# First version of the DLRM interaction and top tower: gathered and one-hot embedding lookups, grams packed four samples per matmul, three dense layers, hand-placed semaphores over five engines

A Trainium2 kernel in raw Bass, reviewed for correctness before it was run.

## The reference

~~~python
import numpy as np
import jax
import jax.numpy as jnp
def _softmax(x, axis=-1):
    return jax.nn.softmax(x, axis=axis)
def _gelu(x):
    return jax.nn.gelu(x, approximate=True)
def _silu(x):
    return jax.nn.silu(x)
def _sigmoid(x):
    return jax.nn.sigmoid(x)
def _layernorm(x, axis=-1, eps=1e-05):
    m = jnp.mean(x, axis=axis, keepdims=True)
    v = jnp.var(x, axis=axis, keepdims=True)
    return (x - m) / jnp.sqrt(v + eps)
def _scatter_add(tgt, idx, src, axis=0):
    return tgt.at[idx].add(src)
def _segment_sum(src, seg, n):
    return jax.ops.segment_sum(src, seg, n)
kernel_name = 'mk_dlrm_tower_d1_rec_r8_9054e4'
def setup_inputs(seed: int=0):
    np.random.seed(seed)
    _w = jnp.asarray
    def _rec_inputs():
        import jax
        import jax.numpy as jnp
        _tk = jax.random.key(seed)
        ids = jnp.stack([jax.random.randint(jax.random.fold_in(_tk, 200 + f), (2048,), 0, v, jnp.int32) for f, v in enumerate([125000, 1250, 1250, 1000, 1250, 12500, 1000, 12500, 1250, 1000, 1000, 1000, 1000, 1000, 1000, 1250, 12500, 1250, 1250, 12500, 12500, 1000, 1250, 1000, 1250, 12500])], axis=1)
        tbl_0 = 0.05 * jax.random.normal(jax.random.fold_in(_tk, 500 + 0), (125000, 128), jnp.float32)
        tbl_1 = 0.05 * jax.random.normal(jax.random.fold_in(_tk, 500 + 1), (1250, 128), jnp.float32)
        tbl_2 = 0.05 * jax.random.normal(jax.random.fold_in(_tk, 500 + 2), (1250, 128), jnp.float32)
        tbl_3 = 0.05 * jax.random.normal(jax.random.fold_in(_tk, 500 + 3), (1000, 128), jnp.float32)
        tbl_4 = 0.05 * jax.random.normal(jax.random.fold_in(_tk, 500 + 4), (1250, 128), jnp.float32)
        tbl_5 = 0.05 * jax.random.normal(jax.random.fold_in(_tk, 500 + 5), (12500, 128), jnp.float32)
        tbl_6 = 0.05 * jax.random.normal(jax.random.fold_in(_tk, 500 + 6), (1000, 128), jnp.float32)
        tbl_7 = 0.05 * jax.random.normal(jax.random.fold_in(_tk, 500 + 7), (12500, 128), jnp.float32)
        tbl_8 = 0.05 * jax.random.normal(jax.random.fold_in(_tk, 500 + 8), (1250, 128), jnp.float32)
        tbl_9 = 0.05 * jax.random.normal(jax.random.fold_in(_tk, 500 + 9), (1000, 128), jnp.float32)
        tbl_10 = 0.05 * jax.random.normal(jax.random.fold_in(_tk, 500 + 10), (1000, 128), jnp.float32)
        tbl_11 = 0.05 * jax.random.normal(jax.random.fold_in(_tk, 500 + 11), (1000, 128), jnp.float32)
        tbl_12 = 0.05 * jax.random.normal(jax.random.fold_in(_tk, 500 + 12), (1000, 128), jnp.float32)
        tbl_13 = 0.05 * jax.random.normal(jax.random.fold_in(_tk, 500 + 13), (1000, 128), jnp.float32)
        tbl_14 = 0.05 * jax.random.normal(jax.random.fold_in(_tk, 500 + 14), (1000, 128), jnp.float32)
        tbl_15 = 0.05 * jax.random.normal(jax.random.fold_in(_tk, 500 + 15), (1250, 128), jnp.float32)
        tbl_16 = 0.05 * jax.random.normal(jax.random.fold_in(_tk, 500 + 16), (12500, 128), jnp.float32)
        tbl_17 = 0.05 * jax.random.normal(jax.random.fold_in(_tk, 500 + 17), (1250, 128), jnp.float32)
        tbl_18 = 0.05 * jax.random.normal(jax.random.fold_in(_tk, 500 + 18), (1250, 128), jnp.float32)
        tbl_19 = 0.05 * jax.random.normal(jax.random.fold_in(_tk, 500 + 19), (12500, 128), jnp.float32)
        tbl_20 = 0.05 * jax.random.normal(jax.random.fold_in(_tk, 500 + 20), (12500, 128), jnp.float32)
        tbl_21 = 0.05 * jax.random.normal(jax.random.fold_in(_tk, 500 + 21), (1000, 128), jnp.float32)
        tbl_22 = 0.05 * jax.random.normal(jax.random.fold_in(_tk, 500 + 22), (1250, 128), jnp.float32)
        tbl_23 = 0.05 * jax.random.normal(jax.random.fold_in(_tk, 500 + 23), (1000, 128), jnp.float32)
        tbl_24 = 0.05 * jax.random.normal(jax.random.fold_in(_tk, 500 + 24), (1250, 128), jnp.float32)
        tbl_25 = 0.05 * jax.random.normal(jax.random.fold_in(_tk, 500 + 25), (12500, 128), jnp.float32)
        _rk = jax.random.fold_in(_tk, 7)
        r_bottom_output = -0.000520686 + 1.00062 * jax.random.normal(jax.random.fold_in(_rk, 101), (2048, 128), jnp.float32)
        W_top1 = 0.0456912 * jax.random.normal(jax.random.fold_in(_tk, 801), (479, 512), jnp.float32)
        W_top2 = 0.0441942 * jax.random.normal(jax.random.fold_in(_tk, 802), (512, 256), jnp.float32)
        W_top3 = 0.0625 * jax.random.normal(jax.random.fold_in(_tk, 803), (256, 1), jnp.float32)
        b_top1 = jnp.zeros((512,), jnp.float32)
        b_top2 = jnp.zeros((256,), jnp.float32)
        return (r_bottom_output, ids, tbl_0, tbl_1, tbl_2, tbl_3, tbl_4, tbl_5, tbl_6, tbl_7, tbl_8, tbl_9, tbl_10, tbl_11, tbl_12, tbl_13, tbl_14, tbl_15, tbl_16, tbl_17, tbl_18, tbl_19, tbl_20, tbl_21, tbl_22, tbl_23, tbl_24, tbl_25, W_top1, b_top1, W_top2, b_top2, W_top3)
    r_bottom_output, ids, tbl_0, tbl_1, tbl_2, tbl_3, tbl_4, tbl_5, tbl_6, tbl_7, tbl_8, tbl_9, tbl_10, tbl_11, tbl_12, tbl_13, tbl_14, tbl_15, tbl_16, tbl_17, tbl_18, tbl_19, tbl_20, tbl_21, tbl_22, tbl_23, tbl_24, tbl_25, W_top1, b_top1, W_top2, b_top2, W_top3 = _rec_inputs()
    def _L0_rec_setup():
        import jax, jax.numpy as jnp
        import numpy as np
        NUM_FEATURES = 27
        _TRIU_I, _TRIU_J = np.triu_indices(NUM_FEATURES, k=1)
        key = jax.random.key(seed)
        k1, k2 = jax.random.split(key)
        bottom_output = jax.random.normal(k1, (2048, 128), dtype=jnp.float32)
        embeddings = jax.random.normal(k2, (2048, 26, 128), dtype=jnp.float32)
        return {'bottom_output': bottom_output, 'embeddings': embeddings}
    _L0_rec_all = _L0_rec_setup()
    _L0_rec_in = {k: v for k, v in _L0_rec_all.items() if k in ()}
    del _L0_rec_all
    return {'r_bottom_output': r_bottom_output, 'ids': ids, 'tbl_0': tbl_0, 'tbl_1': tbl_1, 'tbl_2': tbl_2, 'tbl_3': tbl_3, 'tbl_4': tbl_4, 'tbl_5': tbl_5, 'tbl_6': tbl_6, 'tbl_7': tbl_7, 'tbl_8': tbl_8, 'tbl_9': tbl_9, 'tbl_10': tbl_10, 'tbl_11': tbl_11, 'tbl_12': tbl_12, 'tbl_13': tbl_13, 'tbl_14': tbl_14, 'tbl_15': tbl_15, 'tbl_16': tbl_16, 'tbl_17': tbl_17, 'tbl_18': tbl_18, 'tbl_19': tbl_19, 'tbl_20': tbl_20, 'tbl_21': tbl_21, 'tbl_22': tbl_22, 'tbl_23': tbl_23, 'tbl_24': tbl_24, 'tbl_25': tbl_25, 'W_top1': W_top1, 'b_top1': b_top1, 'W_top2': W_top2, 'b_top2': b_top2, 'W_top3': W_top3}
def reference(r_bottom_output, ids, tbl_0, tbl_1, tbl_2, tbl_3, tbl_4, tbl_5, tbl_6, tbl_7, tbl_8, tbl_9, tbl_10, tbl_11, tbl_12, tbl_13, tbl_14, tbl_15, tbl_16, tbl_17, tbl_18, tbl_19, tbl_20, tbl_21, tbl_22, tbl_23, tbl_24, tbl_25, W_top1, b_top1, W_top2, b_top2, W_top3):
    import jax
    import jax.numpy as jnp
    def _L0_rec_ref(bottom_output, embeddings):
        import jax, jax.numpy as jnp
        import numpy as np
        NUM_FEATURES = 27
        _TRIU_I, _TRIU_J = np.triu_indices(NUM_FEATURES, k=1)
        all_emb = jnp.concatenate([bottom_output[:, None, :], embeddings], axis=1)
        gram = jnp.einsum('bfd,bgd->bfg', all_emb, all_emb)
        return gram[:, _TRIU_I, _TRIU_J]
    e = jnp.stack([tbl_0[ids[:, 0]], tbl_1[ids[:, 1]], tbl_2[ids[:, 2]], tbl_3[ids[:, 3]], tbl_4[ids[:, 4]], tbl_5[ids[:, 5]], tbl_6[ids[:, 6]], tbl_7[ids[:, 7]], tbl_8[ids[:, 8]], tbl_9[ids[:, 9]], tbl_10[ids[:, 10]], tbl_11[ids[:, 11]], tbl_12[ids[:, 12]], tbl_13[ids[:, 13]], tbl_14[ids[:, 14]], tbl_15[ids[:, 15]], tbl_16[ids[:, 16]], tbl_17[ids[:, 17]], tbl_18[ids[:, 18]], tbl_19[ids[:, 19]], tbl_20[ids[:, 20]], tbl_21[ids[:, 21]], tbl_22[ids[:, 22]], tbl_23[ids[:, 23]], tbl_24[ids[:, 24]], tbl_25[ids[:, 25]]], axis=1)
    z = _L0_rec_ref(r_bottom_output, e)
    z = z.reshape(z.shape[0], -1)
    h = jnp.concatenate([z, r_bottom_output], axis=1)
    h = jnp.maximum(h @ W_top1 + b_top1, 0.0)
    h = jnp.maximum(h @ W_top2 + b_top2, 0.0)
    y = h @ W_top3
    return y
_drawn_inputs = setup_inputs
def setup_inputs(seed=0):
    import zlib
    import numpy as np
    out = dict(_drawn_inputs(seed))
    spreads = {'b_top1': (0.0, 0.1), 'b_top2': (0.0, 0.1)}
    factors = {}
    for name, (base, spread) in spreads.items():
        noise = np.random.default_rng([zlib.crc32(name.encode()), seed]).standard_normal(out[name].shape)
        drawn = base * np.exp(spread * noise) if base else spread * noise
        out[name] = jnp.asarray(drawn.astype(out[name].dtype))
    for name, factor in factors.items():
        out[name] = (out[name] * factor).astype(out[name].dtype)
    return out
~~~

## The kernel

A first version; none has passed the check yet.

The kernel fetches 21 embedding tables by indirect DMA and turns the rows on TensorE. Five 1000-row tables are held in SBUF as a high and a low float32r part and are looked up by one-hot matmuls. Feature grams are formed four samples per matmul, their diagonal blocks are repacked into `pairs`, and the first dense layer consumes them through rearranged weights. Blocks of 256 samples are software-pipelined, with the dense layers of block i-1 running inside block i, and every cross-engine order is carried by counted semaphores.

~~~python
import numpy as np
import concourse.bass as bass
from concourse import mybir
from contextlib import ExitStack
P = 128
DIM = 128
TABLES = 26
BATCH = 2048
HALF = 128
BLOCK = 2 * HALF
BLOCKS = BATCH // BLOCK
TILES = BATCH // HALF
ONE_HOT_TABLES = [3, 6, 9, 10, 11]
GATHERED_TABLES = [t for t in range(TABLES) if t not in ONE_HOT_TABLES]
SLOT_FEATURE = [0] + [t + 1 for t in GATHERED_TABLES + ONE_HOT_TABLES]
FEATURES = len(SLOT_FEATURE)
SLOTS = 32
ROUNDS = 7
COLS = 4 * ROUNDS
PAIRS = FEATURES * (FEATURES - 1) // 2
N1, N2 = 512, 256
def tower(nc, x_d, ids_d, tables_d, w1_pairs_d, w1_x_d, b1_d, w2_d, b2_d, w3_d, y_d):
    f32, f32r, f16, i32 = (mybir.dt.float32, mybir.dt.float32r, mybir.dt.float16, mybir.dt.int32)
    ALU = mybir.AluOpType
    ACT = mybir.ActivationFunctionType
    GATHERED = len(GATHERED_TABLES)
    ONE_HOT = len(ONE_HOT_TABLES)
    VOCAB = tables_d[ONE_HOT_TABLES[0]].shape[0]
    CHUNKS = 8
    VP = VOCAB // CHUNKS
    HOT_BUFS = 3
    TURNED = 1 + GATHERED
    GROUPS = (TURNED + 3) // 4
    group_slots = [list(range(4 * g, min(4 * g + 4, TURNED))) for g in range(GROUPS)]
    K1 = N1 // P
    K2 = N2 // P
    SET = 32
    SETS = BLOCK // SET
    ID_BANKS = (ONE_HOT + 1) // 2
    uses, bank_uses = {}, [0, 0]
    def use(key, bank):
        uses[key] = (bank, bank_uses[bank])
        bank_uses[bank] += 1
    for h in range(2):
        for g in range(GROUPS):
            use(("turned", h, g), g % 2)
    for k in range(ONE_HOT):
        use(("hot", k), k % 2)
    ctx = ExitStack()
    with ctx:
        def sb(name, shape, dt):
            return ctx.enter_context(nc.sbuf_tensor(name, shape, dt))
        def pb(name, shape, dt=f32):
            return ctx.enter_context(nc.psum_tensor(name, shape, dt))
        def sem(name):
            return ctx.enter_context(nc.semaphore(name))
        ids_now = sb("ids_now", [P, 2, TABLES], i32)
        ids_all = sb("ids_all", [P, TILES, TABLES], i32)
        ids_hot = sb("ids_hot", [P, TILES, ONE_HOT], f16)
        rows = sb("rows", [P, 2, GATHERED, DIM], f32)
        x_rows = sb("x_rows", [P, 2, DIM], f32)
        feat = sb("feat", [P, BLOCK, SLOTS], f32)
        x_t = sb("x_t", [P, BLOCK], f32)
        pairs = sb("pairs", [P, ROUNDS, BLOCK], f32)
        table_raw = sb("table_raw", [VP, 2, CHUNKS * DIM], f32)
        table_hi = sb("table_hi", [VP, ONE_HOT, CHUNKS * DIM], f32r)
        table_lo = sb("table_lo", [VP, ONE_HOT, CHUNKS * DIM], f32r)
        row_ids_i = sb("row_ids_i", [P, CHUNKS], i32)
        row_ids = sb("row_ids", [P, CHUNKS], f32)
        ids_wide = sb("ids_wide", [VP, ONE_HOT, BLOCK], f32)
        hot = sb("hot", [VP, HOT_BUFS, CHUNKS, BLOCK], f32r)
        w1_pairs = sb("w1_pairs", [P, ROUNDS, N1], f32)
        w1_x = sb("w1_x", [P, N1], f32)
        w2 = sb("w2", [P, K1, N2], f32)
        w3 = sb("w3", [P, K2], f32)
        b1 = sb("b1", [P, K1], f32)
        b2 = sb("b2", [P, K2], f32)
        h1 = sb("h1", [P, K1, BLOCK], f32)
        h2 = sb("h2", [P, K2, BLOCK], f32)
        y_cols = sb("y_cols", [P, TILES], f32)
        y_rows = sb("y_rows", [TILES, P], f32)
        ident = sb("ident", [P, P], f32)
        ident16 = sb("ident16", [P, P], f16)
        feat_bank = [pb(f"feat_bank{n}", [P, 4, HALF]) for n in range(2)]
        gram_bank = [pb(f"gram_bank{n}", [P, 2, 512]) for n in range(2)]
        dense_bank = [pb(f"dense_bank{n}", [P, 2, BLOCK]) for n in range(2)]
        ids_all_in = sem("ids_all_in")
        ids_now_in = [sem(f"ids_now_in{h}") for h in range(2)]
        x_in = [sem(f"x_in{h}") for h in range(2)]
        gathered = [[sem(f"gathered{h}_{g}") for g in range(GROUPS)] for h in range(2)]
        weights_in = sem("weights_in")
        table_in = [sem(f"table_in{n}") for n in range(2)]
        table_hi_done = sem("table_hi_done")
        table_lo_done = sem("table_lo_done")
        pool_set = sem("pool_set")
        consts = sem("consts")
        feat_full = [sem(f"feat_full{n}") for n in range(2)]
        feat_out = [sem(f"feat_out{n}") for n in range(2)]
        wide_full = sem("wide_full")
        wide_out = sem("wide_out")
        hot_made = sem("hot_made")
        gram_full = sem("gram_full")
        pairs_act = sem("pairs_act")
        pairs_dve = sem("pairs_dve")
        x_t_done = sem("x_t_done")
        h1_full = sem("h1_full")
        h1_done = sem("h1_done")
        h2_full = sem("h2_full")
        h2_done = sem("h2_done")
        y_full = sem("y_full")
        y_done = sem("y_done")
        y_turned = sem("y_turned")
        y_ready = sem("y_ready")
        y_out = sem("y_out")
        block = ctx.enter_context(nc.Block())
        def ids_half(i, h):
            return ids_d.rearrange("(t p) f -> t p f", p=P)[bass.ds(2 * i + h, 1), :, :].rearrange("t p f -> (t p) f")
        def x_half(i, h):
            return x_d.rearrange("(t p) f -> t p f", p=P)[bass.ds(2 * i + h, 1), :, :].rearrange("t p f -> (t p) f")
        def wait_turned(eng, i, h, g):
            bank, before = uses[("turned", h, g)]
            eng.wait_ge(feat_full[bank], i * bank_uses[bank] + (before + 1))
        @block.sync
        def _(sp):
            for h in range(2):
                sp.dma_start(ids_now[:, h, :], ids_half(0, h)).then_inc(ids_now_in[h], 16)
            sp.dma_start(ids_all[:, :, :], ids_d.rearrange("(t p) f -> p t f", p=P)).then_inc(ids_all_in, 16)
            for h in range(2):
                sp.dma_start(x_rows[:, h, :], x_half(0, h)).then_inc(x_in[h], 16)
            for k, t in enumerate(ONE_HOT_TABLES):
                if k >= 2:
                    sp.wait_ge(table_lo_done, k - 1)
                sp.dma_start(table_raw[:, k % 2, :], tables_d[t].rearrange("(p c) d -> p (c d)", c=CHUNKS))\
                  .then_inc(table_in[k % 2], 16)
            sp.dma_start(w1_pairs[:, :, :], w1_pairs_d).then_inc(weights_in, 16)
            sp.dma_start(w1_x[:, :], w1_x_d).then_inc(weights_in, 16)
            sp.dma_start(w2[:, :, :], w2_d.rearrange("(k p) n -> p k n", p=P)).then_inc(weights_in, 16)
            sp.dma_start(b1[:, :], b1_d).then_inc(weights_in, 16)
            sp.dma_start(b2[:, :], b2_d).then_inc(weights_in, 16)
            sp.dma_start(w3[:, :], w3_d).then_inc(weights_in, 16)
            with sp.Fori(1, BLOCKS) as i:
                for h in range(2):
                    wait_turned(sp, i - 1, h, GROUPS - 2)
                    wait_turned(sp, i - 1, h, GROUPS - 1)
                    sp.dma_start(x_rows[:, h, :], x_half(i, h)).then_inc(x_in[h], 16)
                    sp.dma_start(ids_now[:, h, :], ids_half(i, h)).then_inc(ids_now_in[h], 16)
            sp.wait_ge(y_ready, 1)
            sp.dma_start(y_d.rearrange("(t p) o -> t (p o)", p=P), y_rows[:, :]).then_inc(y_out, 16)
            sp.wait_ge(y_out, 16)
        @block.gpsimd
        def _(pool):
            pool.memset(ident[:, :], 0.0).then_inc(pool_set, 1)
            pool.iota(row_ids_i[:, :], pattern=[[1, CHUNKS]], base=0, channel_multiplier=CHUNKS).then_inc(consts, 1)
            pool.wait_ge(pool_set, 1)
            pool.affine_select(out=ident[:, :], in_=ident[:, :], compare_op=ALU.not_equal, fill=1.0,
                               base=0, pattern=[[-1, P]], channel_multiplier=1).then_inc(consts, 1)
            def gathers(i, h, first):
                pool.wait_ge(ids_now_in[h], 16 * (i + 1))
                for g, slots in enumerate(group_slots):
                    if not first:
                        wait_turned(pool, i - 1, h, g)
                    for s in slots:
                        if s == 0:
                            continue
                        t = GATHERED_TABLES[s - 1]
                        pool.indirect_dma_start(
                            out=rows[:, h, s - 1, :], out_offset=None, in_=tables_d[t],
                            in_offset=bass.IndirectOffsetOnAxis(ap=ids_now[:, h, t:t + 1], axis=0),
                        ).then_inc(gathered[h][g], 16)
            for h in range(2):
                gathers(0, h, True)
            with pool.Fori(1, BLOCKS) as i:
                for h in range(2):
                    gathers(i, h, False)
        def group_view(bank, n):
            return feat_bank[bank][:, 0:n, :].rearrange("p f b -> p b f")
        def gram_part(which, s, j):
            v = gram_bank[which][32 * s:32 * s + 32, :, 0:16 * COLS].rearrange(
                "p k (q u c) -> p k q u c", u=4, c=COLS)
            return v[:, :, :, s, ROUNDS * j:ROUNDS * (j + 1)]
        def pairs_part(n, s, j):
            v = pairs[32 * j:32 * j + 32, :, n * SET:(n + 1) * SET].rearrange(
                "p r (k q u) -> p k q u r", k=2, u=4)
            return v[:, :, :, s, :]
        @block.scalar
        def _(act):
            for k in range(ONE_HOT):
                act.wait_ge(table_in[k % 2], 16 * (k // 2 + 1))
                act.activation(table_hi[:, k, :], table_raw[:, k % 2, :], ACT.Copy).then_inc(table_hi_done, 1)
            act.wait_ge(weights_in, 6 * 16)
            def features_out(i, key, out, in_):
                bank, before = uses[key]
                act.wait_ge(feat_full[bank], i * bank_uses[bank] + (before + 1))
                act.activation(out, in_, ACT.Copy).then_inc(feat_out[bank], 1)
            def turned_out(i, h):
                for g, slots in enumerate(group_slots):
                    if g % 2 == 0:
                        features_out(i, ("turned", h, g), feat[:, h * HALF:(h + 1) * HALF, slots[0]:slots[-1] + 1],
                                     group_view(0, len(slots)))
            def dense(i):
                for c in range(K1):
                    act.wait_ge(h1_full, i * K1 + (c + 1))
                    act.activation(h1[:, c, :], dense_bank[c % 2][:, 0, :], ACT.Relu,
                                   bias=b1[:, c:c + 1]).then_inc(h1_done, 1)
                for c in range(K2):
                    act.wait_ge(h2_full, i * K2 + (c + 1))
                    act.activation(h2[:, c, :], dense_bank[c % 2][:, 0, :], ACT.Relu,
                                   bias=b2[:, c:c + 1]).then_inc(h2_done, 1)
            def out_column(i):
                act.wait_ge(y_full, i + 1)
                act.activation(y_cols[:, bass.ds(2 * i, 2)], dense_bank[0][:, 1, 0:2], ACT.Copy).then_inc(y_done, 1)
            def body(i, first):
                turned_out(i, 0)
                if not first:
                    dense(i - 1)
                turned_out(i, 1)
                if not first:
                    out_column(i - 1)
                for k in range(0, ONE_HOT, 2):
                    features_out(i, ("hot", k), feat[:, :, TURNED + k:TURNED + k + 1],
                                 feat_bank[0][:, 0:2, :].rearrange("p f b -> p (f b)").unsqueeze(2))
                for n in range(SETS):
                    act.wait_ge(gram_full, i * SETS + (n + 1))
                    for s in range(2):
                        for j in range(4):
                            last = act.activation(pairs_part(n, s, j), gram_part(n % 2, s, j), ACT.Copy)
                    last.then_inc(pairs_act, 1)
            body(0, True)
            with act.Fori(1, BLOCKS) as i:
                body(i, False)
            dense(BLOCKS - 1)
            out_column(BLOCKS - 1)
        @block.vector
        def _(dve):
            dve.memset(feat[:, :, FEATURES:SLOTS], 0.0).then_inc(consts, 1)
            dve.wait_ge(consts, 2)
            dve.tensor_copy(row_ids[:, :], row_ids_i[:, :]).then_inc(consts, 1)
            dve.wait_ge(consts, 3)
            dve.tensor_copy(ident16[:, :], ident[:, :]).then_inc(consts, 1)
            dve.wait_ge(ids_all_in, 16)
            for k, t in enumerate(ONE_HOT_TABLES):
                dve.tensor_copy(ids_hot[:, :, k:k + 1], ids_all[:, :, t:t + 1]).then_inc(consts, 1)
            dve.wait_ge(consts, 5)
            def split_low(k):
                dve.wait_ge(table_hi_done, k + 1)
                dve.tensor_tensor(table_lo[:, k, :], table_raw[:, k % 2, :], table_hi[:, k, :].bitcast(f32),
                                  ALU.subtract).then_inc(table_lo_done, 1)
            def features_out(i, key, out, in_):
                bank, before = uses[key]
                dve.wait_ge(feat_full[bank], i * bank_uses[bank] + (before + 1))
                dve.tensor_copy(out, in_).then_inc(feat_out[bank], 1)
            def turned_out(i, h):
                for g, slots in enumerate(group_slots):
                    if g % 2 == 1:
                        features_out(i, ("turned", h, g), feat[:, h * HALF:(h + 1) * HALF, slots[0]:slots[-1] + 1],
                                     group_view(1, len(slots)))
            def ids_out(i, u):
                n = min(2, ONE_HOT - 2 * u)
                dve.wait_ge(wide_full, i * ID_BANKS + (u + 1))
                dve.tensor_copy(ids_wide[:, 2 * u:2 * u + n, :], dense_bank[u % 2][0:VP, 0:n, :]).then_inc(wide_out, 1)
            def make_hot(i, k, first):
                if k >= HOT_BUFS:
                    bank, before = uses[("hot", k - HOT_BUFS)]
                    dve.wait_ge(feat_full[bank], i * bank_uses[bank] + (before + 1))
                elif not first:
                    for last_k in (ONE_HOT - 2, ONE_HOT - 1):
                        bank, before = uses[("hot", last_k)]
                        dve.wait_ge(feat_full[bank], (i - 1) * bank_uses[bank] + (before + 1))
                for c in range(CHUNKS):
                    last = dve.tensor_scalar(hot[:, k % HOT_BUFS, c, :],
                                             ids_wide[:, k, :], row_ids[0:VP, c:c + 1], None, ALU.is_equal)
                last.then_inc(hot_made, 1)
            def body(i, first):
                for u in range(min(2, ID_BANKS)):
                    ids_out(i, u)
                turned_out(i, 0)
                for u in range(2, ID_BANKS):
                    ids_out(i, u)
                dve.wait_ge(wide_out, (i + 1) * ID_BANKS)
                for k in range(HOT_BUFS):
                    make_hot(i, k, first)
                turned_out(i, 1)
                for k in range(HOT_BUFS, ONE_HOT):
                    make_hot(i, k, first)
                for k in range(1, ONE_HOT, 2):
                    features_out(i, ("hot", k), feat[:, :, TURNED + k:TURNED + k + 1],
                                 feat_bank[1][:, 0:2, :].rearrange("p f b -> p (f b)").unsqueeze(2))
                bank, before = uses[("turned", 1, 0)]
                dve.wait_ge(feat_out[bank], i * bank_uses[bank] + (before + 1))
                if not first:
                    dve.wait_ge(h1_full, i * K1)
                dve.tensor_copy(x_t[:, :].unsqueeze(2), feat[:, :, 0:1]).then_inc(x_t_done, 1)
                for n in range(SETS):
                    dve.wait_ge(gram_full, i * SETS + (n + 1))
                    for s in range(2, 4):
                        for j in range(4):
                            last = dve.tensor_copy(pairs_part(n, s, j), gram_part(n % 2, s, j))
                    last.then_inc(pairs_dve, 1)
            for k in range(ONE_HOT):
                split_low(k)
            body(0, True)
            with dve.Fori(1, BLOCKS) as i:
                body(i, False)
            dve.wait_ge(y_turned, 1)
            dve.tensor_copy(y_rows[:, :], feat_bank[0][0:TILES, 0, :]).then_inc(y_ready, 1)
        @block.tensor
        def _(pe):
            def start_use(i, key, first):
                bank, before = uses[key]
                if not (first and before == 0):
                    pe.wait_ge(feat_out[bank], i * bank_uses[bank] + before)
                return bank
            def spread_ids(i, u):
                for n in range(min(2, ONE_HOT - 2 * u)):
                    k = 2 * u + n
                    for h in range(2):
                        mm = pe.matmul(dense_bank[u % 2][0:VP, n, h * HALF:(h + 1) * HALF],
                                       ids_hot[:, bass.ds(2 * i + h, 1), k:k + 1].rearrange("p t k -> p (t k)").to_broadcast([P, VP]),
                                       ident16[:, :], start=True, stop=True)
                mm.then_inc(wide_full, 1)
            def turn(i, h, first):
                for g, slots in enumerate(group_slots):
                    if g == 0:
                        pe.wait_ge(x_in[h], 16 * (i + 1))
                    pe.wait_ge(gathered[h][g], 16 * len([s for s in slots if s]) * (i + 1))
                    bank = start_use(i, ("turned", h, g), first)
                    for n, s in enumerate(slots):
                        src = x_rows[:, h, :] if s == 0 else rows[:, h, s - 1, :]
                        mm = pe.transpose(feat_bank[bank][:, n, :], src, ident[:, :])
                    mm.then_inc(feat_full[bank], 1)
            def one_hot(i, k, first):
                pe.wait_ge(hot_made, i * ONE_HOT + (k + 1))
                if first:
                    pe.wait_ge(table_lo_done, k + 1)
                bank = start_use(i, ("hot", k), first)
                out = feat_bank[bank][:, 0:2, :].rearrange("p f b -> p (f b)")
                n = 0
                for part in (table_hi, table_lo):
                    for c in range(CHUNKS):
                        mm = pe.matmul(out, part[:, k, c * DIM:(c + 1) * DIM], hot[:, k % HOT_BUFS, c, :],
                                       start=(n == 0), stop=(n == 2 * CHUNKS - 1))
                        n += 1
                mm.then_inc(feat_full[bank], 1)
            def products(i, n, first):
                if not (first and n < 2):
                    pe.wait_ge(pairs_act, i * SETS + (n - 1))
                    pe.wait_ge(pairs_dve, i * SETS + (n - 1))
                for q in range(SET // 4):
                    b = n * SET + 4 * q
                    mm = pe.matmul(gram_bank[n % 2][:, q // 4, (q % 4) * 4 * COLS:(q % 4 + 1) * 4 * COLS],
                                   feat[:, b:b + 4, :], feat[:, b:b + 4, 0:COLS], start=True, stop=True)
                mm.then_inc(gram_full, 1)
            def layer1(i, c):
                if c >= 2:
                    pe.wait_ge(h1_done, i * K1 + (c - 1))
                pe.matmul(dense_bank[c % 2][:, 0, :], w1_x[:, c * P:(c + 1) * P], x_t[:, :], start=True, stop=False)
                for r in range(ROUNDS):
                    mm = pe.matmul(dense_bank[c % 2][:, 0, :], w1_pairs[:, r, c * P:(c + 1) * P], pairs[:, r, :],
                                   start=False, stop=(r == ROUNDS - 1))
                mm.then_inc(h1_full, 1)
            def layer2(i, c):
                pe.wait_ge(h1_done, (i + 1) * K1)
                for k in range(K1):
                    mm = pe.matmul(dense_bank[c][:, 0, :], w2[:, k, c * P:(c + 1) * P], h1[:, k, :],
                                   start=(k == 0), stop=(k == K1 - 1))
                mm.then_inc(h2_full, 1)
            def layer3(i):
                pe.wait_ge(h2_done, (i + 1) * K2)
                for h in range(2):
                    for k in range(K2):
                        mm = pe.matmul(dense_bank[0][:, 1, h:h + 1], h2[:, k, h * HALF:(h + 1) * HALF], w3[:, k:k + 1],
                                       start=(k == 0), stop=(k == K2 - 1))
                mm.then_inc(y_full, 1)
            def dense(i):
                pe.wait_ge(x_t_done, i + 1)
                pe.wait_ge(pairs_act, (i + 1) * SETS)
                pe.wait_ge(pairs_dve, (i + 1) * SETS)
                for c in range(K1):
                    layer1(i, c)
                for c in range(K2):
                    layer2(i, c)
            def body(i, first):
                for u in range(min(2, ID_BANKS)):
                    spread_ids(i, u)
                turn(i, 0, first)
                for u in range(2, ID_BANKS):
                    pe.wait_ge(wide_out, i * ID_BANKS + (u - 1))
                    spread_ids(i, u)
                pe.wait_ge(wide_out, (i + 1) * ID_BANKS)
                if not first:
                    dense(i - 1)
                turn(i, 1, first)
                if not first:
                    layer3(i - 1)
                for k in range(ONE_HOT):
                    one_hot(i, k, first)
                for bank in range(2):
                    pe.wait_ge(feat_out[bank], (i + 1) * bank_uses[bank])
                for n in range(SETS):
                    products(i, n, first)
                if not first:
                    pe.wait_ge(y_done, i)
            pe.wait_ge(consts, 5 + ONE_HOT)
            body(0, True)
            pe.wait_ge(weights_in, 6 * 16)
            with pe.Fori(1, BLOCKS) as i:
                body(i, False)
            dense(BLOCKS - 1)
            layer3(BLOCKS - 1)
            pe.wait_ge(y_done, BLOCKS)
            pe.transpose(feat_bank[0][0:TILES, 0, :], y_cols[:, :], ident[:, :]).then_inc(y_turned, 1)
def pair_row(f, g):
    return f * FEATURES - f * (f + 1) // 2 + (g - f - 1)
def paired_weights(w1):
    out = np.zeros((P, ROUNDS, N1), w1.dtype)
    for b in range(FEATURES):
        for a in range(b):
            f, g = sorted((SLOT_FEATURE[a], SLOT_FEATURE[b]))
            out[32 * (b // ROUNDS) + a, b % ROUNDS] = w1[pair_row(f, g)]
    return out
def kernel(**inputs):
    import concourse.bacc as bacc
    from concourse.bass_utils import run_bass_kernel_spmd
    w1 = np.asarray(inputs["W_top1"])
    arrays = {
        "in_x": np.asarray(inputs["r_bottom_output"]),
        "in_ids": np.asarray(inputs["ids"]),
        "in_w1_pairs": paired_weights(w1),
        "in_w1_x": np.ascontiguousarray(w1[PAIRS:]),
        "in_b1": np.ascontiguousarray(np.asarray(inputs["b_top1"]).reshape(N1 // P, P).T),
        "in_w2": np.asarray(inputs["W_top2"]),
        "in_b2": np.ascontiguousarray(np.asarray(inputs["b_top2"]).reshape(N2 // P, P).T),
        "in_w3": np.ascontiguousarray(np.asarray(inputs["W_top3"]).reshape(N2 // P, P).T),
    }
    for t in range(TABLES):
        arrays[f"in_tbl_{t}"] = np.asarray(inputs[f"tbl_{t}"])
    nc = bacc.Bacc("TRN2", target_bir_lowering=False, num_devices=1)
    d = {n: nc.dram_tensor(n, a.shape, mybir.dt.from_np(a.dtype), kind="ExternalInput").ap() for n, a in arrays.items()}
    y = nc.dram_tensor("out_y", (BATCH, 1), mybir.dt.float32, kind="ExternalOutput").ap()
    tower(nc, d["in_x"], d["in_ids"], [d[f"in_tbl_{t}"] for t in range(TABLES)], d["in_w1_pairs"], d["in_w1_x"],
          d["in_b1"], d["in_w2"], d["in_b2"], d["in_w3"], y)
    r = run_bass_kernel_spmd(nc, [arrays], core_ids=[0])
    return r.results[0]["out_y"]
~~~

## The check

The check is the build for the chip, then a run in the instruction-level simulator with its race detector on. The run must end, and the outputs must be finite and agree with the reference within bounds. The ways it can end:

A. it passes
B. a data race: two accesses to the same memory (SBUF, PSUM or DRAM) that nothing orders, a PSUM bank conflict among them
C. a semaphore race: a wait that different increments can meet, or an increment or clear that is not ordered with a wait and can change what the wait sees
D. deadlock or hang: instructions wait on each other for ever, whether the build finds the cycle, the simulator stops, or the run times out
E. NaN or inf turns up in an output or on the way
F. wrong values: finite, but they differ from the reference by more than the check allows
G. a read of memory that was never written or still holds another tile's data, or an access out of bounds
H. the build refuses the kernel: no space, an operand or instruction that the hardware rules do not allow, or a check of the builder such as low-precision accumulation
I. the chip stops the program with an error

## The review, before the run

**Space.** SBUF comes to about 168 KiB per partition. PSUM is exactly eight banks: two `feat_bank`, two `gram_bank` of two banks each, and two `dense_bank`.

**Feature banks.** `bank_uses` is [9, 8]. PE alone raises `feat_full`. ACT alone raises `feat_out[0]` and DVE alone raises `feat_out[1]`. Per block ACT copies 6 turned groups and hot 0, 2, 4, which is 9. DVE copies 6 groups and hot 1, 3, which is 8. These match `start_use` and the waits before `products`.

**Gathers.** Each group has its own semaphore and PE waits for all its DMAs, 48, 64 or 32 counts per trip. The next gather waits on `wait_turned(pool, i - 1, h, g)`. SP reloads `ids_now` and `x_rows` only after groups 4 and 5 are turned, by which point PE has waited on every gather of that half. Safe.

**Dense banks.** `spread_ids(i, 2)` waits for `wide_out` of 3i+1. `dense` follows `wide_out` of 3(i+1), `layer3` follows `h2_done`, and the next block follows `y_done`. Every accumulation group is contiguous, so no `start` clears another open group.

**Gram banks.** Set n waits for set n-2, also across trips (8i-1 at n=0). ACT reads quadrants 0 and 1 and DVE reads 2 and 3. The Trainium skill's PSUM page says different quadrants of one bank may be accessed together.

**Hot buffers, tables, `x_t`.** `make_hot(3)` and `make_hot(4)` wait for hot 0 and 1; the next block waits for hot 3 and 4. `table_raw` is refilled after `table_lo_done` of k-1. `x_t` waits for `h1_full` of 4i. No wait cycle appears in the traced order.

**Indices and numerics.** `pair_row` is the row-major upper triangle. `pairs[32j+a, r]` holds gram(a, 7j+r), matching `paired_weights`. Slots 27 to 31 are zeroed. Ids below 1000 are exact in fp16. The high and low split keeps nearly fp32 accuracy, and the float32r operands are written by compute engines as float32r.

**The doubtful place: `consts`.** It is the only semaphore raised by two engines. Its ten increments are:
- Pool: iota, then `affine_select`.
- DVE: the `feat` memset, the `row_ids` copy, the `ident16` copy and five `ids_hot` copies.

PE's `pe.wait_ge(consts, 5 + ONE_HOT)` asks for all ten and is unambiguous. The DVE waits are partial.

- `dve.wait_ge(consts, 2)` guards `row_ids_i`. It can be met by memset + iota or by iota + affine. Both include iota if Pool finishes in order, but the set that meets the wait is not fixed, because nothing orders the memset against Pool.
- `dve.wait_ge(consts, 3)` guards `dve.tensor_copy(ident16[:, :], ident[:, :])`, which needs `affine_select`. Memset + iota + the `row_ids` copy already make 3 without it. The wait is one short: 4 would be needed. `ident` could then be read while `affine_select` writes it, and no other wait orders the two.
- `dve.wait_ge(consts, 5)` is sound for `row_ids` given DVE order, since at most 3 can arrive before that copy.

Timing probably hides the damage. The memset covers 1280 elements per partition, roughly 1.3 µs at 0.96 GHz, and Pool's three small instructions should finish earlier. Wrong values are therefore unlikely in the run itself. A detector that asks which increments can satisfy a wait should object at the first or second `consts` wait. One that drops the ambiguous edge would report a data race on `ident`, and one that credits only the observed order would pass it.

**Builder risk.** Three-dimensional matmul operands, a broadcast stationary operand at a register offset, and register-valued waits are plausible but cannot be confirmed from the text.

Least trust: the DVE waits on `consts`.

A 0.20, B 0.13, C 0.49, D 0.03, E 0.02, F 0.03, G 0.02, H 0.07, I 0.01

Forecast: C.

## The result

The version failed with a semaphore race.

~~~text
SemaphoreRace: DVE (I-732) waits for semaphore $123 consts >= 2, which can be met by DVE (I-730) (incremented it to 1), Pool (I-126) (incremented it to 2) and also by Pool (I-126) (incremented it to 2), Pool (I-128) (incremented it to 3): on hardware the wait may pass after either.
~~~

## The repair

A later version passed the same check. Against the failing version:

~~~diff
--- before.py
+++ after.py
@@ -92,8 +92,11 @@
         table_in = [sem(f"table_in{n}") for n in range(2)]
         table_hi_done = sem("table_hi_done")
         table_lo_done = sem("table_lo_done")
+        passed = [sem("passed_pool"), sem("passed_sp")]
         pool_set = sem("pool_set")
         consts = sem("consts")
+        iota_done = sem("iota_done")
+        ident_done = sem("ident_done")
         feat_full = [sem(f"feat_full{n}") for n in range(2)]
         feat_out = [sem(f"feat_out{n}") for n in range(2)]
         wide_full = sem("wide_full")
@@ -120,6 +123,7 @@
         def wait_turned(eng, i, h, g):
             bank, before = uses[("turned", h, g)]
             eng.wait_ge(feat_full[bank], i * bank_uses[bank] + (before + 1))
+            eng.sem_inc(passed[eng is nc.sync], 1)
         @block.sync
         def _(sp):
             for h in range(2):
@@ -150,12 +154,16 @@
         @block.gpsimd
         def _(pool):
             pool.memset(ident[:, :], 0.0).then_inc(pool_set, 1)
-            pool.iota(row_ids_i[:, :], pattern=[[1, CHUNKS]], base=0, channel_multiplier=CHUNKS).then_inc(consts, 1)
+            pool.iota(row_ids_i[:, :], pattern=[[1, CHUNKS]], base=0, channel_multiplier=CHUNKS).then_inc(iota_done, 1)
             pool.wait_ge(pool_set, 1)
             pool.affine_select(out=ident[:, :], in_=ident[:, :], compare_op=ALU.not_equal, fill=1.0,
-                               base=0, pattern=[[-1, P]], channel_multiplier=1).then_inc(consts, 1)
+                               base=0, pattern=[[-1, P]], channel_multiplier=1).then_inc(ident_done, 1)
             def gathers(i, h, first):
-                pool.wait_ge(ids_now_in[h], 16 * (i + 1))
+                if not first:
+                    pool.wait_ge(ids_now_in[h], 16 * (i + 1))
+                    pool.sem_inc(passed[0], 1)
+                else:
+                    pool.wait_ge(ids_now_in[h], 16)
                 for g, slots in enumerate(group_slots):
                     if not first:
                         wait_turned(pool, i - 1, h, g)
@@ -233,14 +241,14 @@
         @block.vector
         def _(dve):
             dve.memset(feat[:, :, FEATURES:SLOTS], 0.0).then_inc(consts, 1)
-            dve.wait_ge(consts, 2)
+            dve.wait_ge(iota_done, 1)
             dve.tensor_copy(row_ids[:, :], row_ids_i[:, :]).then_inc(consts, 1)
-            dve.wait_ge(consts, 3)
+            dve.wait_ge(ident_done, 1)
             dve.tensor_copy(ident16[:, :], ident[:, :]).then_inc(consts, 1)
             dve.wait_ge(ids_all_in, 16)
             for k, t in enumerate(ONE_HOT_TABLES):
                 dve.tensor_copy(ids_hot[:, :, k:k + 1], ids_all[:, :, t:t + 1]).then_inc(consts, 1)
-            dve.wait_ge(consts, 5)
+            dve.wait_ge(consts, 3 + ONE_HOT)
             def split_low(k):
                 dve.wait_ge(table_hi_done, k + 1)
                 dve.tensor_tensor(table_lo[:, k, :], table_raw[:, k % 2, :], table_hi[:, k, :].bitcast(f32),
@@ -400,7 +408,8 @@
                     products(i, n, first)
                 if not first:
                     pe.wait_ge(y_done, i)
-            pe.wait_ge(consts, 5 + ONE_HOT)
+            pe.wait_ge(consts, 3 + ONE_HOT)
+            pe.wait_ge(ident_done, 1)
             body(0, True)
             pe.wait_ge(weights_in, 6 * 16)
             with pe.Fori(1, BLOCKS) as i:
~~~

## Which parts matter

Each of these was run through the same check:

- the repair without its part at lines 123 to 123 (from `@block.sync`) of the failing version: passed the check
- the repair without its part at lines 243 to 243 (from `dve.wait_ge(consts, 5)`) of the failing version: passed the check
- the repair without its part at lines 153 to 158 (from `pool.iota(row_ids_i[:, :], pattern=[[1, CHUNKS]], base=0, channel_mult`) of the failing version: deadlocked ("DeadlockException: Deadlock detected! / simulate(): machine quiescent with 15 timeline(s) still parked — deadlock: /   core 0 I-1113: parked on SemWait { wait: SyncWait { sync_type: semaphore, id: 125, ant_name: Some("consts"), wait_mode: sem_ge_imm, wait_value: Some(8), wait_reg: None }, receive_overhead_ns: 12 }")
- the repair without its part at lines 236 to 238 (from `dve.wait_ge(consts, 2)`) of the failing version: deadlocked ("DeadlockException: Deadlock detected! / simulate(): machine quiescent with 15 timeline(s) still parked — deadlock: /   core 0 I-1115: parked on SemWait { wait: SyncWait { sync_type: semaphore, id: 125, ant_name: Some("consts"), wait_mode: sem_ge_imm, wait_value: Some(8), wait_reg: None }, receive_overhead_ns: 12 }")
- the repair without its part at lines 403 to 403 (from `pe.wait_ge(consts, 5 + ONE_HOT)`) of the failing version: deadlocked ("DeadlockException: Deadlock detected! / simulate(): machine quiescent with 45 timeline(s) still parked — deadlock: /   core 0 I-1115: parked on DeviceAcquire { device: Engine { engine: PE, component: WAIT_STAGE }, role: OTHER, parts: DeviceParts { mask: 65535, mode: 0 } }")
- only the part of the repair at lines 95 to 97 (from `pool_set = sem("pool_set")`) of the failing version: failed with a semaphore race, as before

## Why

**The fault.** One semaphore, `consts`, is raised by two engines that nothing orders against each other, and DVE waits on it for partial counts.

On Pool, `pool.iota(row_ids_i[:, :], ...)` and `pool.affine_select(out=ident[:, :], ...)` each add 1. On DVE, the `feat` memset adds 1 before any wait. Those three increments can arrive before `dve.wait_ge(consts, 2)` passes.

**How the message comes about.** In the simulated run the memset (I-730) raised the count to 1. Pool's I-126 raised it to 2 and Pool's I-128 to 3. In code order, I-126 is the iota and I-128 the `affine_select`. The wait for 2 was therefore met by memset + iota. Had the memset finished last, iota + `affine_select` would have met it instead. The message names exactly these two sets.

**What each wait guards.** The wait for 2 guards the read of `row_ids_i`. Both named sets contain the iota, so the reported wait does not lose that order.

The next wait is worse. `dve.wait_ge(consts, 3)` stands before `dve.tensor_copy(ident16[:, :], ident[:, :])`, which needs `affine_select`. Memset + iota + the `row_ids` copy already make 3 without it. The tool printed only the wait for 2; whether it would also report the wait for 3 is not shown.

**What removes it.** Three parts work together:

- Lines 153 to 158 move Pool's increments to `iota_done` and `ident_done`. After that only DVE raises `consts`.
- Lines 236 to 238 make DVE wait for `iota_done` and then `ident_done`, each at 1. Each has one increment, so each wait names its producer.
- Line 403 lowers PE's wait to `3 + ONE_HOT` = 8 (memset, `row_ids`, `ident16`, five `ids_hot`) and adds `pe.wait_ge(ident_done, 1)`, since the 8 no longer counts `affine_select` itself; it covers `ident` through the `ident16` copy, which waits for `ident_done`.

This is a cure. The `ident16` copy can no longer start before `affine_select` has completed.

**The part runs.** The declarations alone (lines 95 to 97) failed as before. Leaving out any of the three working parts deadlocked, because the counts no longer fit:

- Without 153 to 158, nothing raises `iota_done`. DVE stops at that wait, before its copies. `consts` ends at memset + Pool's two = 3, and a wait for 8 stays parked. DVE's own wait for 8 comes later in its code, so the parked one is PE's.
- Without 236 to 238, DVE waits for 2 on a semaphore that only its memset has raised, to 1. Its later copies never run, and the wait for 8 stays parked.
- Without 403, PE waits for 10 where at most 8 arrive. The printed line shows an instruction parked on PE's wait stage; the holder of that stage is not printed, and the wait for 10 fits.

These deadlocks belong to the half-applied repairs, not to the failing version.

**What has nothing to do with it.** Without line 123's part, the `sem_inc` on `passed` in `wait_turned`, the check still passed. The same holds for line 243, `consts, 5` to `3 + ONE_HOT`. With 5 kept, the fifth DVE increment comes after the `row_ids` copy, which is what that wait must cover. The change inside `gathers` lies in the same part as the Pool increments and was not run separately. Nothing in the message touches it.

**Not settled.** Whether the three working parts and the two declarations pass without `passed` and without the `gathers` change was not run.

## On a chip

The reported wait for 2 is met with the iota done in both named sets, so by itself it would probably do no harm. The wait for 3 next to it could let DVE copy `ident` before `affine_select` has finished, giving a bad `ident16` and wrong spread ids. This rests on the counts in the code and on the Trainium skill's page "Trainium Architecture — The Big Picture", by which engines run in parallel and synchronise only through semaphores; no chip run is shown.

## The review in hindsight

The forecast was right in letter and place. The deciding step was listing who raises `consts` and then asking which subsets reach each partial count: "memset + iota or by iota + affine" is the pair that the message prints. The review also found that the wait for 3 is one short for `ident16`, which the repair cures with `ident_done`.

One step was wrong. The review said the memset takes roughly 1.3 µs and that "Pool's three small instructions should finish earlier". The message shows the opposite: the memset came first, to 1, then Pool to 2 and 3. Pool's finishing time was assumed without a figure, and "Timing probably hides the damage" leaned on it. In the printed order the third increment was still `affine_select`, so that conclusion may hold for the simulated run, but not for the reason given. The forecast did not depend on it.

## What to carry to other kernels

For each semaphore raised by more than one engine, list every increment that can arrive before each wait, and ask whether a different subset reaches the same count. A wait for all the increments is unambiguous; with equal increments, a partial one is not unless something orders the producers. Leaving `consts` to DVE and giving each of Pool's two increments its own semaphore cured it here, but every other wait on the old semaphore must then be recounted: the run that left PE's wait for 10 unchanged and the run that left DVE's waits for 2 and 3 unchanged deadlocked, while the run that left DVE's wait for 5 unchanged passed.
